# A change to a kernel

A Trainium2 kernel in Tile for eight cores. Each change is traced through the code before it is run; then its result is given, and at the end why.

## The inputs

From the reference program:

~~~python
kernel_name = 'mk_adj_preln_d2_adj_512_702b9b'
_drawn_inputs = setup_float32
def setup_float32(seed: int = 0):
    np.random.seed(seed)
    _w = jnp.asarray
    def _rec_inputs():
        import jax
        import jax.numpy as jnp
        _gk = jax.random.key(0)
        x = -0.0002928 + 1 * jax.random.normal(jax.random.fold_in(_gk, 1), (4096, 512), jnp.float32)
        _w = (1.0 + jnp.arange(4096, dtype=jnp.float32)) ** -0.5
        _w = _w / _w.mean()
        _pij = jnp.clip(0.00195312 * _w[:, None] * _w[None, :], 0.0, 1.0)
        _a = jax.random.uniform(jax.random.fold_in(_gk, 2), (4096, 4096)) < _pij
        _af = _a.astype(jnp.float32)
        adj = _af
        return x, adj
    x, adj = _rec_inputs()
    def _L0_gnn_setup():
        import jax, jax.numpy as jnp
        import numpy as np
        N = 8192
        D_IN = 512
        D_OUT = 512
        NEG_BIG = -9000000000000000.0
        key = jax.random.key(0)
        kx, ka, kw, kb, kn, ke = jax.random.split(key, 6)
        x = jax.random.normal(kx, (N, D_IN), dtype=jnp.float32)
        adj = (jax.random.uniform(ka, (N, N)) > 0.9).astype(jnp.float32)
        stdv = 1.0 / np.sqrt(D_OUT)
        weight = jax.random.uniform(kw, (D_IN, D_OUT), minval=-stdv, maxval=stdv, dtype=jnp.float32)
        bias = jax.random.uniform(kb, (D_OUT,), minval=-stdv, maxval=stdv, dtype=jnp.float32)
        node_w = jax.random.uniform(kn, (D_IN, 1), minval=-1.0, maxval=1.0, dtype=jnp.float32)
        stdv_e = 1.0 / np.sqrt(D_IN)
        edge_w = jax.random.uniform(ke, (D_IN, D_IN), minval=-stdv_e, maxval=stdv_e, dtype=jnp.float32)
        return {'x': x, 'adj': adj, 'weight': weight, 'bias': bias, 'node_w': node_w, 'edge_w': edge_w}
    _L0_gnn_all = _L0_gnn_setup()
    _L0_gnn_in = {k: v for k, v in _L0_gnn_all.items() if k in ('weight', 'bias', 'node_w', 'edge_w', )}
    del _L0_gnn_all
    def _L1_gnn_setup():
        import jax, jax.numpy as jnp
        import numpy as np
        key = jax.random.key(0)
        k1, k2, k3 = jax.random.split(key, 3)
        N, D_in, D_out = (8192, 512, 512)
        features = jax.random.normal(k1, (N, D_in), dtype=jnp.float32)
        adj = jax.random.uniform(k2, (N, N), dtype=jnp.float32)
        limit = float(np.sqrt(6.0 / (D_in + D_out)))
        weight = jax.random.uniform(k3, (D_in, D_out), dtype=jnp.float32, minval=-limit, maxval=limit)
        return {'features': features, 'adj': adj, 'weight': weight}
    _L1_gnn_all = _L1_gnn_setup()
    _L1_gnn_in = {k: v for k, v in _L1_gnn_all.items() if k in ('weight', )}
    del _L1_gnn_all
    return {
        "x": x,
        "adj": adj,
        "L0_gnn_weight": _L0_gnn_in["weight"],
        "L0_gnn_bias": _L0_gnn_in["bias"],
        "L0_gnn_node_w": _L0_gnn_in["node_w"],
        "L0_gnn_edge_w": _L0_gnn_in["edge_w"],
        "L1_gnn_weight": _L1_gnn_in["weight"],
    }
def setup_float32(seed=0):
    import zlib
    import numpy as np
    out = dict(_drawn_inputs(seed))
    spreads = {}
    factors = {'L0_gnn_weight': 29.767, 'L0_gnn_node_w': 28.863, 'L0_gnn_edge_w': 35.327}
    for name, (base, spread) in spreads.items():
        noise = np.random.default_rng([zlib.crc32(name.encode()), seed]).standard_normal(out[name].shape)
        drawn = base * np.exp(spread * noise) if base else spread * noise
        out[name] = jnp.asarray(drawn.astype(out[name].dtype))
    for name, factor in factors.items():
        out[name] = (out[name] * factor).astype(out[name].dtype)
    return out
def setup_inputs():
    return {k: jnp.asarray(v).astype(jnp.bfloat16) for k, v in setup_float32(0).items()}
~~~

## The kernel

This version passes the check below.

~~~python
from contextlib import ExitStack
from concourse import mybir
BF = mybir.dt.bfloat16
F32 = mybir.dt.float32
I32 = mybir.dt.int32
PE = mybir.EngineType.PE
ALU = mybir.AluOpType
ACT = mybir.ActivationFunctionType
AX = mybir.AxisListType
ALL = [list(range(8))]
def input_shard_spec():
    cores = ("core_a", "core_b", "hbm")
    return {"x": (cores, None), "adj": (cores, None)}
def kernel(tc, ins, outs):
    with ExitStack() as ctx:
        _kernel(ctx, tc, ins, outs[0])
def _kernel(ctx, tc, ins, out):
    nc = tc.nc
    x, adj = ins["x"], ins["adj"]
    w0, b0 = ins["L0_gnn_weight"], ins["L0_gnn_bias"]
    nw, ew, w1 = ins["L0_gnn_node_w"], ins["L0_gnn_edge_w"], ins["L1_gnn_weight"]
    big = ctx.enter_context(tc.sbuf_pool(name="big", bufs=1))
    wk = ctx.enter_context(tc.sbuf_pool(name="wk", bufs=1))
    ps = ctx.enter_context(tc.psum_pool(name="ps", bufs=1))
    ctx.enter_context(tc.manual_schedule(engines={PE, mybir.EngineType.Activation, mybir.EngineType.DVE, mybir.EngineType.SP}))
    g1 = [big.tile([128, 2, 8, 512], BF, name=f"g1_{b}") for b in range(2)]
    g2 = [big.tile([128, 8, 512], BF, name=f"g2_{t}") for t in range(4)]
    lg_all = big.tile([128, 8, 4], F32, name="lg_all")
    adjT = [big.tile([128, 16, 4, 32], F32, name=f"adjT{t}") for t in range(4)]
    adjn = [big.tile([128, 4, 1024], BF, name=f"adjn{t}") for t in range(4)]
    xt = [big.tile([128, 512], BF, name=f"xt{t}") for t in range(4)]
    x1s = [big.tile([128, 512], F32, name=f"x1_{t}") for t in range(4)]
    hhT = [big.tile([128, 4, 128], BF, name=f"hhT{t}") for t in range(4)]
    nwb = big.tile([128, 512], BF, name="nwb")
    bb = big.tile([128, 512], BF, name="bb")
    idf = big.tile([128, 128], F32, name="idf")
    sel = big.tile([128, 4, 32], F32, name="sel")
    grp = big.tile([128, 4], F32, name="grp")
    ones = big.tile([128, 128], F32, name="ones")
    eps = big.tile([128, 1], F32, name="eps")
    lg = big.tile([128, 4], F32, name="lg")
    att = big.tile([128, 4], F32, name="att")
    nd = big.tile([128, 64], F32, name="nd")
    rsum = [big.tile([128, 4], F32, name=f"rsum{t}") for t in range(4)]
    def piece(t):
        return g1[t // 2][:, t % 2]
    def wload(w, nm, *deps):
        t = wk.tile([128, 2, 2, 512], BF, name=nm, tag="w", bufs=2)
        after(nc.sync.dma_start(out=t[:], in_=w.rearrange("(kb p e) n -> p kb e n", p=128, e=2)), *deps)
        return t
    def after(later, *insts):
        for i in insts:
            tc.add_manual_dep(later.ins, i.ins.name, mybir.DependencyInfo(
                mybir.DependencyClass.Sync, mybir.DependencyReason.DATA), reason="order of use")
        return later
    adjr = adj.rearrange("(b g i e) j -> b e i g j", g=4, i=32, e=2)
    def adj_load(t, *insts):
        for q in range(4):
            after(nc.sync.dma_start(out=adjn[t][q * 32:(q + 1) * 32],
                                    in_=adjr[t // 2, t % 2][:, :, q * 1024:(q + 1) * 1024]), *insts)
    xr = x.rearrange("(b p e) f -> b e p f", p=128, e=2)
    for t in range(4):
        nc.sync.dma_start(out=xt[t][:], in_=xr[t // 2, t % 2])
        if t == 1:
            ewt = wload(ew, "ewt")
    adj_load(0)
    zero = wk.tile([128, 1024], F32, name="mk", tag="mk", bufs=6)
    nc.vector.memset(zero[:, 0:256], 0.0)
    nc.vector.memset(eps[:], 1e-5)
    nc.scalar.activation(nd[:, 0:1], eps[:], ACT.Sqrt)
    nc.gpsimd.memset(idf[:], 0.0)
    nc.gpsimd.affine_select(out=idf[:], in_=idf[:], compare_op=ALU.not_equal, fill=1.0, base=0,
                            pattern=[[-1, 128]], channel_multiplier=1)
    nc.gpsimd.memset(ones[:], 1.0)
    warm = ps.tile([128, 512], F32, name="warm", tag="acc", bufs=3)
    for i in range(9):
        nc.tensor.matmul(warm[:], zero[:].bitcast(BF)[:, 0:128], zero[:].bitcast(BF)[:, 0:512], start=True, stop=True)
    def stats(src):
        st = wk.tile([128, 6], F32, name="st", tag="st", bufs=4)
        mv = wk.tile([128, 2], F32, name="mv", tag="mv", bufs=6)
        rs = wk.tile([128, 2], F32, name="rs", tag="rs", bufs=6)
        nc.vector.bn_stats(st[:], src)
        nc.vector.bn_aggr(mv[:], st[:])
        nc.scalar.activation(rs[:, 1:2], mv[:, 1:2], ACT.Sqrt, bias=eps[:], scale=1.0)
        return mv, rs
    def normed(src, mv, rs):
        nc.vector.reciprocal(rs[:, 0:1], rs[:, 1:2])
        n = wk.tile([128, 512], BF, name="n", tag="n", bufs=2)
        nc.vector.tensor_scalar(n[:], src, mv[:, 0:1], rs[:, 0:1], ALU.subtract, ALU.mult)
        return n
    def transposed(n):
        pt = ps.tile([128, 2, 128], F32, name="pt", tag="tr", bufs=2)
        for kb in range(2):
            nc.tensor.transpose(pt[:, kb], n[:].bitcast(F32)[:, kb * 128:(kb + 1) * 128], idf[:])
        return pt
    def relu_of(pt):
        hT = wk.tile([128, 512], BF, name="hT", tag="hT", bufs=4)
        nc.vector.tensor_scalar(hT[:], pt[:].rearrange("p a b -> p (a b)").bitcast(BF), 0.0, None, ALU.max)
        return hT[:].rearrange("p (kb i e) -> p kb i e", e=2, kb=2)
    def rows_matmul(hT, w):
        pm = ps.tile([128, 512], F32, name="pm", tag="s", bufs=3)
        for k in range(4):
            nc.tensor.matmul(pm[:], hT[:, k // 2, :, k % 2], w[:, k // 2, k % 2], start=(k == 0), stop=(k == 3))
        o = wk.tile([128, 512], BF, name="o", tag="o", bufs=4)
        return o, nc.scalar.activation(o[:], pm[:], ACT.Copy)
    def send(c, dst, src, sem):
        inc = c.remote_dma_broadcast_einops(dst, src, remote_sem=sem, repeat="R p f -> S p R f")
        c.wait_inc(sem, inc, acquire=[dst])
    def send_chunks(c, dst, src, sem):
        inc = c.remote_dma_broadcast_einops(dst, src, remote_sem=sem, repeat="R (s u) f -> S (R u) s f",
                                            sizes={"u": 16})
        c.wait_inc(sem, inc, acquire=[dst])
    def adj_prep(t, g):
        nc.vector.transpose(adjT[t][:, :, g], adjn[t][:, g].bitcast(F32).rearrange("p (r m u) -> p m r u", r=2, u=16))
        nc.vector.tensor_scalar(adjn[t][:, g], adjn[t][:, g], 0.0, -9e15, ALU.is_le, ALU.mult)
    masked = {}
    cmax = {}
    nmx = {}
    def natural(ap, b):
        return ap.rearrange("p (r b j e) -> p b r j e", r=2, b=2, e=2)[:, b]
    def score(t, g, b):
        if t not in cmax:
            cmax[t] = wk.tile([128, 4, 2], F32, name="cmax", tag="cmax", bufs=2)
        if (t, g) not in masked:
            masked[t, g] = wk.tile([128, 1024], F32, name="mk", tag="mk", bufs=6)
        pm = ps.tile([128, 2, 2, 128], F32, name="pm", tag="s", bufs=3)
        for k in range(4):
            for q in range(4):
                nc.tensor.matmul(pm[q * 32:(q + 1) * 32], hhT[t][:, k, g * 32:(g + 1) * 32],
                                 g1[b][:, :, 2 * q:2 * q + 2, k * 128:(k + 1) * 128], start=(k == 0), stop=(k == 3))
        nc.vector.tensor_tensor_reduce(
            natural(masked[t, g][:], b), pm[:].rearrange("p e r j -> p r j e"), natural(adjn[t][:, g], b),
            1.0, -3.0e38, ALU.add, ALU.max, cmax[t][:, g, b:b + 1])
    mx = {}
    def row_max(t):
        mx[t] = wk.tile([128, 4], F32, name="mx", tag="mx", bufs=2)
        nc.vector.tensor_reduce(mx[t][:], cmax[t][:], AX.X, ALU.max, negate=True)
    mq = {}
    def row_max_quadrants(t):
        pq = ps.tile([128, 2, 128], F32, name="pq", tag="tr", bufs=2)
        nc.tensor.transpose(pq[0:4, 0], mx[t][:], idf[:])
        mq[t] = wk.tile([4, 32], F32, name="mq", tag="mq", bufs=2)
        nc.vector.tensor_reduce(mq[t][:], pq[0:4, 0].rearrange("g (q i) -> g i q", q=4), AX.X, ALU.min)
    def exps(t):
        mr = wk.tile([4, 4, 32], F32, name="mr", tag="mr", bufs=1)
        nc.scalar.activation(mr[:], mq[t][:].unsqueeze(1).to_broadcast([4, 4, 32]), ACT.Copy)
        pq = ps.tile([128, 2, 128], F32, name="pq", tag="tr", bufs=2)
        nc.tensor.transpose(pq[:, 0, 0:4], mr[:].rearrange("g q i -> g (q i)"), idf[0:4, 0:4])
        nmx[t] = wk.tile([128, 4], F32, name="nmx", tag="nmx", bufs=2)
        nc.scalar.activation(nmx[t][:], pq[:, 0, 0:4], ACT.Copy)
        for g in range(4):
            nc.scalar.activation(adjn[t][:, g], masked[t, g][:], ACT.Exp, bias=nmx[t][:, g:g + 1], scale=1.0,
                                 accum_out=rsum[t][:, g:g + 1])
    PT = {}
    accs = {}
    def att_transpose(t, g):
        if t not in PT:
            PT[t] = wk.tile([128, 16, 4, 32], F32, name="PT", tag="PT", bufs=2)
        nc.vector.transpose(PT[t][:, :, g], adjn[t][:, g].bitcast(F32).rearrange("p (r m u) -> p m r u", r=2, u=16))
    def half(T, b):
        return T[:].bitcast(BF)[:, b * 8:b * 8 + 8]
    def att_mult(t, b):
        nc.vector.tensor_tensor(half(PT[t], b), half(PT[t], b), half(adjT[t], b), ALU.mult)
    def lhs(T, m, e):
        return T[:].bitcast(BF).rearrange("p m g (i e) -> p m e g i", e=2)[:, m, e]
    def attend(t, b, ss=range(8)):
        if b == 0 and ss[0] == 0:
            accs[t] = ps.tile([128, 512], F32, name="acc", tag="acc", bufs=3)
        for s in ss:
            for e in range(2):
                nc.tensor.matmul(accs[t][:], lhs(PT[t], b * 8 + s, e), g2[2 * b + e][:, s],
                                 start=(b == 0 and s == 0 and e == 0), stop=(b == 1 and s == 7 and e == 1))
    lgf = lg_all[:].rearrange("p a b -> p (a b)")
    def node_max():
        nc.vector.tensor_reduce(nd[:, 4:5], lgf, AX.X, ALU.max)
        p1 = ps.tile([128, 512], F32, name="p1", tag="s", bufs=3)
        nc.tensor.transpose(p1[0:1, 0:128], nd[:, 4:5], idf[:])
        nc.vector.tensor_reduce(nd[0:1, 0:1], p1[0:1, 0:128], AX.X, ALU.max, negate=True)
    def node_exp():
        p2 = ps.tile([128, 512], F32, name="p2", tag="s", bufs=3)
        nc.tensor.matmul(p2[:, 0:1], ones[0:1, :], nd[0:1, 0:1], start=True, stop=True)
        nc.vector.tensor_copy(nd[:, 1:2], p2[:, 0:1])
        nc.scalar.activation(nd[:, 16:48], lgf, ACT.Exp, bias=nd[:, 1:2], scale=1.0, accum_out=nd[:, 2:3])
        nc.scalar.activation(nd[:, 8:12], lg[:], ACT.Exp, bias=nd[:, 1:2], scale=1.0)
    def node_sum():
        p3 = ps.tile([128, 512], F32, name="p3", tag="s", bufs=3)
        nc.tensor.matmul(p3[:, 0:1], ones[:], nd[:, 2:3], start=True, stop=True)
        nc.vector.reciprocal(nd[:, 3:4], p3[:, 0:1])
        nc.vector.tensor_scalar(att[:], nd[:, 8:12], nd[:, 3:4], None, ALU.mult)
    scl = {}
    def scales(t):
        p4 = ps.tile([128, 2, 128], F32, name="p4", tag="tr", bufs=2)
        nc.tensor.matmul(p4[:, 0, 0:4], sel[:].rearrange("p q i -> p (q i)"), rsum[t][:], start=True, stop=True)
        w = wk.tile([128, 8], F32, name="sc", tag="sc", bufs=4)
        nc.vector.tensor_tensor_reduce(w[:, 0:4], p4[:, 0, 0:4], grp[:], 1.0, 0.0, ALU.mult, ALU.add, w[:, 4:5])
        nc.vector.reciprocal(w[:, 5:6], w[:, 4:5])
        nc.vector.tensor_tensor(w[:, 6:7], w[:, 5:6], att[:, t:t + 1], ALU.mult)
        scl[t] = w[:, 6:7]
    h2n, h2T = {}, {}
    def close0(t):
        nc.vector.scalar_tensor_tensor(x1s[t][:], accs[t][:], scl[t], x1s[t][:], ALU.mult, ALU.add)
        mv, rs = stats(x1s[t][:])
        h2n[t] = normed(x1s[t][:], mv, rs)
    def close0_transpose(t):
        h2T[t] = relu_of(transposed(h2n[t]))
    def close0_send(t):
        o, _ = rows_matmul(h2T[t], w1t)
        send_chunks(c, piece(t), o[:], c.sems[t])
    def layer1(t, pcs, first, last, tag="acc"):
        if first:
            accs[t] = ps.tile([128, 512], F32, name="acc", tag=tag, bufs=3)
        todo = [(pc, s) for pc in pcs for s in range(8)]
        for i, (pc, s) in enumerate(todo):
            nc.tensor.matmul(accs[t][:], lhs(adjT[t], pc // 2 * 8 + s, pc % 2), piece(pc)[:, s],
                             start=(first and i == 0), stop=(last and i == len(todo) - 1))
    outr = out.rearrange("(c b p e) f -> b e p c f", p=128, e=2, c=8)
    def close1(t):
        o = wk.tile([128, 512], BF, name="o", tag="o", bufs=4)
        nc.vector.scalar_tensor_tensor(o[:], accs[t][:], 0.0, x1s[t][:], ALU.max, ALU.add)
        send(c, g2[t][:], o[:], c.sems[t])
        nc.sync.dma_start(out=outr[t // 2, t % 2], in_=g2[t][:])
    cc = tc.collective(replica_groups=ALL, shared_outs=[g[:] for g in g1 + g2] + [lg_all[:]], sems=9)
    c = cc.__enter__()
    s1 = c.sems
    hTs, ev, sev = [], [], []
    def head(t):
        pm = ps.tile([128, 4, 128], F32, name="pm", tag="s", bufs=3)
        for kc in range(4):
            for k in range(4):
                nc.tensor.matmul(pm[:, kc], ewt[:, k // 2, k % 2, kc * 128:(kc + 1) * 128],
                                 hTs[t][:, k // 2, :, k % 2], start=(k == 0), stop=(k == 3))
        ev.append(nc.scalar.activation(hhT[t][:], pm[:], ACT.Copy))
        send(c, piece(t), hhT[t][:].rearrange("p a b -> p (a b)"), s1[t])
    def support(t):
        o, e = rows_matmul(hTs[t], w0t)
        sev.append(e)
        send_chunks(c, g2[t][:], o[:], s1[4 + t])
    st = {0: stats(xt[0][:]), 1: stats(xt[1][:])}
    for t in range(4):
        n = normed(xt[t][:], *st[t])
        if t < 2:
            st[t + 2] = stats(xt[t + 2][:])
        hTs.append(relu_of(transposed(n)))
        head(t)
    w0t = wload(w0, "w0t", ev[0])
    adj_load(1, ev[3])
    for g in range(4):
        adj_prep(0, g)
    support(0)
    support(1)
    nc.sync.dma_start(out=nwb[:], in_=nw[:, :].rearrange("k o -> (o k)").unsqueeze(0).to_broadcast([128, 512]))
    nc.sync.dma_start(out=bb[:], in_=b0[:].unsqueeze(0).to_broadcast([128, 512]))
    for t in range(4):
        nb = wk.tile([128, 1], F32, name="nb", tag="nb", bufs=2)
        mv, rs = st[t]
        nc.vector.scalar_tensor_tensor(nb[:], mv[:, 0:1], -1.0, rs[:, 0:1], ALU.mult, ALU.mult)
        if t % 2 == 0:
            hf2 = wk.tile([128, 1024], F32, name="mk", tag="mk", bufs=6)
        hf = hf2[:, t % 2 * 512:t % 2 * 512 + 512]
        nc.scalar.activation(hf, xt[t][:], ACT.Relu, bias=nb[:], scale=rs[:, 0:1])
        nc.vector.tensor_tensor_reduce(hf, hf, nwb[:], 1.0, 0.0, ALU.mult, ALU.add, lg[:, t:t + 1])
        nc.gpsimd.tensor_tensor(x1s[t][:], xt[t][:], bb[:], ALU.add)
    send(c, lg_all[:], lg[:], s1[8])
    nc.vector.tensor_reduce(sel[:, 0], idf[:].rearrange("p (q i) -> p i q", q=4), AX.X, ALU.add)
    for q in range(1, 4):
        nc.vector.tensor_copy(sel[:, q], sel[:, 0])
    nc.vector.tensor_reduce(grp[:], idf[:].rearrange("p (q i) -> p q i", q=4), AX.X, ALU.add)
    for g in range(4):
        score(0, g, 0)
    support(2)
    adj_load(2, sev[0])
    support(3)
    adj_load(3, sev[3])
    w1t = wload(w1, "w1t", sev[3])
    cc.__exit__(None, None, None)
    for g in range(4):
        score(0, g, 1)
    row_max(0)
    for t in range(1, 4):
        for g in range(4):
            adj_prep(t, g)
            score(t, g, 0)
            if g == 0:
                row_max_quadrants(t - 1)
            score(t, g, 1)
            if g == 0:
                exps(t - 1)
            if t == 3:
                att_transpose(0, g)
                if g == 3:
                    att_mult(0, 0)
        row_max(t)
    att_mult(0, 1)
    attend(0, 0, range(0, 2))
    row_max_quadrants(3)
    attend(0, 0, range(2, 4))
    exps(3)
    cc = tc.collective(replica_groups=ALL, shared_outs=[g[:] for g in g1], sems=4)
    c = cc.__enter__()
    for g in range(4):
        att_transpose(1, g)
    attend(0, 0, range(4, 8))
    node_max()
    attend(0, 1, range(0, 3))
    node_exp()
    attend(0, 1, range(3, 6))
    node_sum()
    scales(0)
    att_mult(1, 0)
    att_mult(1, 1)
    attend(0, 1, range(6, 8))
    for t in range(1, 4):
        close0(t - 1)
        if t < 3:
            for g in range(4):
                att_transpose(t + 1, g)
            att_mult(t + 1, 0)
            att_mult(t + 1, 1)
        attend(t, 0)
        close0_transpose(t - 1)
        attend(t, 1, range(0, 2))
        close0_send(t - 1)
        attend(t, 1, range(2, 6))
        scales(t)
        attend(t, 1, range(6, 8))
    close0(3)
    layer1(0, (0, 1), True, False)
    close0_transpose(3)
    layer1(1, (0,), True, False)
    close0_send(3)
    cc.__exit__(None, None, None)
    layer1(1, (1,), False, False)
    layer1(2, (0, 1), True, False, "s")
    cc = tc.collective(replica_groups=ALL, shared_outs=[g[:] for g in g2], sems=4)
    c = cc.__enter__()
    layer1(0, (2, 3), False, True)
    close1(0)
    layer1(1, (2, 3), False, True)
    close1(1)
    layer1(2, (2, 3), False, True)
    close1(2)
    layer1(3, (0, 1, 2, 3), True, True)
    close1(3)
    cc.__exit__(None, None, None)
~~~

## The check

Each version is built for the chip and then run in the instruction-level simulator with its race detector on. The run must end, and the outputs must be finite and agree with the reference within bounds. A version can fail by a data race, a semaphore race, a deadlock, NaN or inf, wrong values, a read of memory that it has not written, or a refusal by the build. The simulator fills memory that was never written with NaN and refuses most reads of bytes that still belong to an earlier tile. Tile gives a tile its slot at its first write; tiles of one tag take their slots in the order in which the code first writes them, while other ready work may be reordered; a deadlock over slots is found when the kernel is built.

## Change 1, to the kernel above

~~~diff
--- before.py
+++ after.py
@@ -3,7 +3,6 @@
 BF = mybir.dt.bfloat16
 F32 = mybir.dt.float32
 I32 = mybir.dt.int32
-PE = mybir.EngineType.PE
 ALU = mybir.AluOpType
 ACT = mybir.ActivationFunctionType
 AX = mybir.AxisListType
@@ -22,7 +21,7 @@
     big = ctx.enter_context(tc.sbuf_pool(name="big", bufs=1))
     wk = ctx.enter_context(tc.sbuf_pool(name="wk", bufs=1))
     ps = ctx.enter_context(tc.psum_pool(name="ps", bufs=1))
-    ctx.enter_context(tc.manual_schedule(engines={PE, mybir.EngineType.Activation, mybir.EngineType.DVE, mybir.EngineType.SP}))
+    ctx.enter_context(tc.manual_schedule(engines=None))
     g1 = [big.tile([128, 2, 8, 512], BF, name=f"g1_{b}") for b in range(2)]
     g2 = [big.tile([128, 8, 512], BF, name=f"g2_{t}") for t in range(4)]
     lg_all = big.tile([128, 8, 4], F32, name="lg_all")
@@ -35,13 +34,13 @@
     bb = big.tile([128, 512], BF, name="bb")
     idf = big.tile([128, 128], F32, name="idf")
     sel = big.tile([128, 4, 32], F32, name="sel")
-    grp = big.tile([128, 4], F32, name="grp")
+    grp = big.tile([128, 4, 2], F32, name="grp")
     ones = big.tile([128, 128], F32, name="ones")
     eps = big.tile([128, 1], F32, name="eps")
     lg = big.tile([128, 4], F32, name="lg")
     att = big.tile([128, 4], F32, name="att")
     nd = big.tile([128, 64], F32, name="nd")
-    rsum = [big.tile([128, 4], F32, name=f"rsum{t}") for t in range(4)]
+    rsum = [big.tile([128, 4, 2], F32, name=f"rsum{t}") for t in range(4)]
     def piece(t):
         return g1[t // 2][:, t % 2]
     def wload(w, nm, *deps):
@@ -54,17 +53,19 @@
                 mybir.DependencyClass.Sync, mybir.DependencyReason.DATA), reason="order of use")
         return later
     adjr = adj.rearrange("(b g i e) j -> b e i g j", g=4, i=32, e=2)
-    def adj_load(t, *insts):
+    def adj_load(t, gs, *insts):
         for q in range(4):
-            after(nc.sync.dma_start(out=adjn[t][q * 32:(q + 1) * 32],
-                                    in_=adjr[t // 2, t % 2][:, :, q * 1024:(q + 1) * 1024]), *insts)
+            after(nc.sync.dma_start(out=adjn[t][q * 32:(q + 1) * 32, gs],
+                                    in_=adjr[t // 2, t % 2][:, gs, q * 1024:(q + 1) * 1024]), *insts)
     xr = x.rearrange("(b p e) f -> b e p f", p=128, e=2)
     for t in range(4):
         nc.sync.dma_start(out=xt[t][:], in_=xr[t // 2, t % 2])
         if t == 1:
             ewt = wload(ew, "ewt")
-    adj_load(0)
-    zero = wk.tile([128, 1024], F32, name="mk", tag="mk", bufs=6)
+    w0t = wload(w0, "w0t")
+    nc.sync.dma_start(out=nwb[:], in_=nw[:, :].rearrange("k o -> (o k)").unsqueeze(0).to_broadcast([128, 512]))
+    adj_load(0, slice(0, 2))
+    zero = wk.tile([128, 512], F32, name="mk", tag="mk", bufs=12)
     nc.vector.memset(zero[:, 0:256], 0.0)
     nc.vector.memset(eps[:], 1e-5)
     nc.scalar.activation(nd[:, 0:1], eps[:], ACT.Sqrt)
@@ -72,6 +73,11 @@
     nc.gpsimd.affine_select(out=idf[:], in_=idf[:], compare_op=ALU.not_equal, fill=1.0, base=0,
                             pattern=[[-1, 128]], channel_multiplier=1)
     nc.gpsimd.memset(ones[:], 1.0)
+    nc.vector.tensor_reduce(sel[:, 0], idf[:].rearrange("p (q i) -> p i q", q=4), AX.X, ALU.add)
+    for q in range(1, 4):
+        nc.vector.tensor_copy(sel[:, q], sel[:, 0])
+    for b in range(2):
+        nc.vector.tensor_reduce(grp[:, :, b], idf[:].rearrange("p (q i) -> p q i", q=4), AX.X, ALU.add)
     warm = ps.tile([128, 512], F32, name="warm", tag="acc", bufs=3)
     for i in range(9):
         nc.tensor.matmul(warm[:], zero[:].bitcast(BF)[:, 0:128], zero[:].bitcast(BF)[:, 0:512], start=True, stop=True)
@@ -112,45 +118,41 @@
         c.wait_inc(sem, inc, acquire=[dst])
     def adj_prep(t, g):
         nc.vector.transpose(adjT[t][:, :, g], adjn[t][:, g].bitcast(F32).rearrange("p (r m u) -> p m r u", r=2, u=16))
-        nc.vector.tensor_scalar(adjn[t][:, g], adjn[t][:, g], 0.0, -9e15, ALU.is_le, ALU.mult)
-    masked = {}
-    cmax = {}
-    nmx = {}
+        eng = nc.vector if t < 2 else nc.gpsimd
+        eng.tensor_scalar(adjn[t][:, g], adjn[t][:, g], 0.0, -9e15, ALU.is_le, ALU.mult)
+    masked, cmax, mx, nmx = {}, {}, {}, {}
     def natural(ap, b):
-        return ap.rearrange("p (r b j e) -> p b r j e", r=2, b=2, e=2)[:, b]
+        return ap.rearrange("p (r b f) -> p b r f", r=2, b=2)[:, b]
     def score(t, g, b):
         if t not in cmax:
             cmax[t] = wk.tile([128, 4, 2], F32, name="cmax", tag="cmax", bufs=2)
-        if (t, g) not in masked:
-            masked[t, g] = wk.tile([128, 1024], F32, name="mk", tag="mk", bufs=6)
+        mk = masked[t, g, b] = wk.tile([128, 512], F32, name="mk", tag="mk", bufs=12)
         pm = ps.tile([128, 2, 2, 128], F32, name="pm", tag="s", bufs=3)
         for k in range(4):
             for q in range(4):
                 nc.tensor.matmul(pm[q * 32:(q + 1) * 32], hhT[t][:, k, g * 32:(g + 1) * 32],
                                  g1[b][:, :, 2 * q:2 * q + 2, k * 128:(k + 1) * 128], start=(k == 0), stop=(k == 3))
         nc.vector.tensor_tensor_reduce(
-            natural(masked[t, g][:], b), pm[:].rearrange("p e r j -> p r j e"), natural(adjn[t][:, g], b),
+            mk[:].rearrange("p (r j e) -> p r j e", r=2, e=2), pm[:].rearrange("p e r j -> p r j e"),
+            natural(adjn[t][:, g], b).rearrange("p r (j e) -> p r j e", e=2),
             1.0, -3.0e38, ALU.add, ALU.max, cmax[t][:, g, b:b + 1])
-    mx = {}
     def row_max(t):
-        mx[t] = wk.tile([128, 4], F32, name="mx", tag="mx", bufs=2)
-        nc.vector.tensor_reduce(mx[t][:], cmax[t][:], AX.X, ALU.max, negate=True)
-    mq = {}
-    def row_max_quadrants(t):
-        pq = ps.tile([128, 2, 128], F32, name="pq", tag="tr", bufs=2)
-        nc.tensor.transpose(pq[0:4, 0], mx[t][:], idf[:])
-        mq[t] = wk.tile([4, 32], F32, name="mq", tag="mq", bufs=2)
-        nc.vector.tensor_reduce(mq[t][:], pq[0:4, 0].rearrange("g (q i) -> g i q", q=4), AX.X, ALU.min)
+        m = wk.tile([128, 4], F32, name="mx", tag="mx", bufs=2)
+        nc.vector.tensor_reduce(m[:], cmax[t][:], AX.X, ALU.max, negate=True)
+        mx[t] = wk.tile([32, 4, 4], F32, name="mq", tag="mq", bufs=2)
+        for q in range(4):
+            nc.scalar.activation(mx[t][:, q], m[q * 32:(q + 1) * 32], ACT.Copy)
     def exps(t):
-        mr = wk.tile([4, 4, 32], F32, name="mr", tag="mr", bufs=1)
-        nc.scalar.activation(mr[:], mq[t][:].unsqueeze(1).to_broadcast([4, 4, 32]), ACT.Copy)
-        pq = ps.tile([128, 2, 128], F32, name="pq", tag="tr", bufs=2)
-        nc.tensor.transpose(pq[:, 0, 0:4], mr[:].rearrange("g q i -> g (q i)"), idf[0:4, 0:4])
+        m = wk.tile([32, 4], F32, name="mr", tag="mr", bufs=2)
+        nc.vector.tensor_reduce(m[:], mx[t][:].rearrange("p q g -> p g q"), AX.X, ALU.min)
         nmx[t] = wk.tile([128, 4], F32, name="nmx", tag="nmx", bufs=2)
-        nc.scalar.activation(nmx[t][:], pq[:, 0, 0:4], ACT.Copy)
-        for g in range(4):
-            nc.scalar.activation(adjn[t][:, g], masked[t, g][:], ACT.Exp, bias=nmx[t][:, g:g + 1], scale=1.0,
-                                 accum_out=rsum[t][:, g:g + 1])
+        for q in range(4):
+            nc.scalar.activation(nmx[t][q * 32:(q + 1) * 32], m[:], ACT.Copy)
+        for b in range(2):
+            for g in range(4):
+                nc.scalar.activation(natural(adjn[t][:, g], b), masked[t, g, b][:].rearrange("p (r f) -> p r f", r=2),
+                                     ACT.Exp, bias=nmx[t][:, g:g + 1], scale=1.0,
+                                     accum_out=rsum[t][:, g, b:b + 1])
     PT = {}
     accs = {}
     def att_transpose(t, g):
@@ -173,34 +175,39 @@
     lgf = lg_all[:].rearrange("p a b -> p (a b)")
     def node_max():
         nc.vector.tensor_reduce(nd[:, 4:5], lgf, AX.X, ALU.max)
-        p1 = ps.tile([128, 512], F32, name="p1", tag="s", bufs=3)
+        p1 = ps.tile([128, 256], F32, name="p1", tag="tr", bufs=2)
         nc.tensor.transpose(p1[0:1, 0:128], nd[:, 4:5], idf[:])
         nc.vector.tensor_reduce(nd[0:1, 0:1], p1[0:1, 0:128], AX.X, ALU.max, negate=True)
     def node_exp():
-        p2 = ps.tile([128, 512], F32, name="p2", tag="s", bufs=3)
+        p2 = ps.tile([128, 256], F32, name="p2", tag="tr", bufs=2)
         nc.tensor.matmul(p2[:, 0:1], ones[0:1, :], nd[0:1, 0:1], start=True, stop=True)
         nc.vector.tensor_copy(nd[:, 1:2], p2[:, 0:1])
         nc.scalar.activation(nd[:, 16:48], lgf, ACT.Exp, bias=nd[:, 1:2], scale=1.0, accum_out=nd[:, 2:3])
         nc.scalar.activation(nd[:, 8:12], lg[:], ACT.Exp, bias=nd[:, 1:2], scale=1.0)
     def node_sum():
-        p3 = ps.tile([128, 512], F32, name="p3", tag="s", bufs=3)
+        p3 = ps.tile([128, 256], F32, name="p3", tag="tr", bufs=2)
         nc.tensor.matmul(p3[:, 0:1], ones[:], nd[:, 2:3], start=True, stop=True)
         nc.vector.reciprocal(nd[:, 3:4], p3[:, 0:1])
         nc.vector.tensor_scalar(att[:], nd[:, 8:12], nd[:, 3:4], None, ALU.mult)
     scl = {}
     def scales(t):
         p4 = ps.tile([128, 2, 128], F32, name="p4", tag="tr", bufs=2)
-        nc.tensor.matmul(p4[:, 0, 0:4], sel[:].rearrange("p q i -> p (q i)"), rsum[t][:], start=True, stop=True)
-        w = wk.tile([128, 8], F32, name="sc", tag="sc", bufs=4)
-        nc.vector.tensor_tensor_reduce(w[:, 0:4], p4[:, 0, 0:4], grp[:], 1.0, 0.0, ALU.mult, ALU.add, w[:, 4:5])
-        nc.vector.reciprocal(w[:, 5:6], w[:, 4:5])
-        nc.vector.tensor_tensor(w[:, 6:7], w[:, 5:6], att[:, t:t + 1], ALU.mult)
-        scl[t] = w[:, 6:7]
+        nc.tensor.matmul(p4[:, 0, 0:8], sel[:].rearrange("p q i -> p (q i)"), rsum[t][:].rearrange("p g b -> p (g b)"),
+                         start=True, stop=True)
+        w = wk.tile([128, 12], F32, name="sc", tag="sc", bufs=4)
+        nc.vector.tensor_tensor_reduce(w[:, 0:8], p4[:, 0, 0:8], grp[:].rearrange("p g b -> p (g b)"), 1.0, 0.0,
+                                       ALU.mult, ALU.add, w[:, 8:9])
+        nc.vector.reciprocal(w[:, 9:10], w[:, 8:9])
+        nc.vector.tensor_tensor(w[:, 10:11], w[:, 9:10], att[:, t:t + 1], ALU.mult)
+        scl[t] = w[:, 10:11]
     h2n, h2T = {}, {}
+    st = {}
     def close0(t):
         nc.vector.scalar_tensor_tensor(x1s[t][:], accs[t][:], scl[t], x1s[t][:], ALU.mult, ALU.add)
-        mv, rs = stats(x1s[t][:])
-        h2n[t] = normed(x1s[t][:], mv, rs)
+    def close0_norm(t):
+        st[t] = stats(x1s[t][:])
+    def close0_normed(t):
+        h2n[t] = normed(x1s[t][:], *st[t])
     def close0_transpose(t):
         h2T[t] = relu_of(transposed(h2n[t]))
     def close0_send(t):
@@ -235,95 +242,146 @@
         o, e = rows_matmul(hTs[t], w0t)
         sev.append(e)
         send_chunks(c, g2[t][:], o[:], s1[4 + t])
-    st = {0: stats(xt[0][:]), 1: stats(xt[1][:])}
+    pts, ns = [], []
+    st[0] = stats(xt[0][:])
+    st[1] = stats(xt[1][:])
+    ns.append(normed(xt[0][:], *st[0]))
+    pts.append(transposed(ns[0]))
+    st[2] = stats(xt[2][:])
+    ns.append(normed(xt[1][:], *st[1]))
+    pts.append(transposed(ns[1]))
+    hTs.append(relu_of(pts[0]))
+    head(0)
+    st[3] = stats(xt[3][:])
+    hTs.append(relu_of(pts[1]))
+    ns.append(normed(xt[2][:], *st[2]))
+    pts.append(transposed(ns[2]))
+    head(1)
+    ns.append(normed(xt[3][:], *st[3]))
+    hTs.append(relu_of(pts[2]))
+    pts.append(transposed(ns[3]))
+    head(2)
+    hTs.append(relu_of(pts[3]))
+    head(3)
+    adj_load(0, slice(2, 4), ev[1])
+    adj_load(1, slice(0, 4), ev[1])
+    nbs, hfs = [], []
     for t in range(4):
-        n = normed(xt[t][:], *st[t])
-        if t < 2:
-            st[t + 2] = stats(xt[t + 2][:])
-        hTs.append(relu_of(transposed(n)))
-        head(t)
-    w0t = wload(w0, "w0t", ev[0])
-    adj_load(1, ev[3])
-    for g in range(4):
-        adj_prep(0, g)
-    support(0)
-    support(1)
-    nc.sync.dma_start(out=nwb[:], in_=nw[:, :].rearrange("k o -> (o k)").unsqueeze(0).to_broadcast([128, 512]))
+        mv, rs = st[t]
+        nbs.append(wk.tile([128, 1], F32, name="nb", tag="nb", bufs=4))
+        nc.vector.scalar_tensor_tensor(nbs[t][:], mv[:, 0:1], -1.0, rs[:, 0:1], ALU.mult, ALU.mult)
+    adj_prep(0, 0)
+    adj_prep(0, 1)
+    for t in range(4):
+        support(t)
+        hfs.append(wk.tile([128, 512], F32, name="mk", tag="mk", bufs=12))
+        nc.scalar.activation(hfs[t][:], xt[t][:], ACT.Relu, bias=nbs[t][:], scale=st[t][1][:, 0:1])
+        nc.vector.tensor_tensor_reduce(hfs[t][:], hfs[t][:], nwb[:], 1.0, 0.0, ALU.mult, ALU.add, lg[:, t:t + 1])
+    send(c, lg_all[:], lg[:], s1[8])
     nc.sync.dma_start(out=bb[:], in_=b0[:].unsqueeze(0).to_broadcast([128, 512]))
-    for t in range(4):
-        nb = wk.tile([128, 1], F32, name="nb", tag="nb", bufs=2)
-        mv, rs = st[t]
-        nc.vector.scalar_tensor_tensor(nb[:], mv[:, 0:1], -1.0, rs[:, 0:1], ALU.mult, ALU.mult)
-        if t % 2 == 0:
-            hf2 = wk.tile([128, 1024], F32, name="mk", tag="mk", bufs=6)
-        hf = hf2[:, t % 2 * 512:t % 2 * 512 + 512]
-        nc.scalar.activation(hf, xt[t][:], ACT.Relu, bias=nb[:], scale=rs[:, 0:1])
-        nc.vector.tensor_tensor_reduce(hf, hf, nwb[:], 1.0, 0.0, ALU.mult, ALU.add, lg[:, t:t + 1])
-        nc.gpsimd.tensor_tensor(x1s[t][:], xt[t][:], bb[:], ALU.add)
-    send(c, lg_all[:], lg[:], s1[8])
-    nc.vector.tensor_reduce(sel[:, 0], idf[:].rearrange("p (q i) -> p i q", q=4), AX.X, ALU.add)
-    for q in range(1, 4):
-        nc.vector.tensor_copy(sel[:, q], sel[:, 0])
-    nc.vector.tensor_reduce(grp[:], idf[:].rearrange("p (q i) -> p q i", q=4), AX.X, ALU.add)
-    for g in range(4):
-        score(0, g, 0)
-    support(2)
-    adj_load(2, sev[0])
-    support(3)
-    adj_load(3, sev[3])
+    adj_load(2, slice(0, 4), sev[1])
+    adj_load(3, slice(0, 4), sev[3])
     w1t = wload(w1, "w1t", sev[3])
     cc.__exit__(None, None, None)
+    for t in range(4):
+        nc.gpsimd.tensor_tensor(x1s[t][:], xt[t][:], bb[:], ALU.add)
+    for t in range(2):
+        for g in range(4):
+            if t or g >= 2:
+                adj_prep(t, g)
+            score(t, g, 0)
     for g in range(4):
         score(0, g, 1)
     row_max(0)
-    for t in range(1, 4):
+    for g in range(4):
+        score(1, g, 1)
+        if g == 0:
+            exps(0)
+    row_max(1)
+    def PTs(t):
         for g in range(4):
-            adj_prep(t, g)
-            score(t, g, 0)
-            if g == 0:
-                row_max_quadrants(t - 1)
-            score(t, g, 1)
-            if g == 0:
-                exps(t - 1)
-            if t == 3:
-                att_transpose(0, g)
-                if g == 3:
-                    att_mult(0, 0)
-        row_max(t)
+            att_transpose(t, g)
+    adj_prep(2, 0)
+    score(2, 0, 0)
+    exps(1)
+    score(2, 0, 1)
+    adj_prep(2, 1)
+    score(2, 1, 0)
+    score(2, 1, 1)
+    adj_prep(2, 2)
+    PTs(0)
+    att_mult(0, 0)
+    score(2, 2, 0)
+    adj_prep(2, 3)
+    score(2, 2, 1)
+    score(2, 3, 0)
+    attend(0, 0)
     att_mult(0, 1)
-    attend(0, 0, range(0, 2))
-    row_max_quadrants(3)
-    attend(0, 0, range(2, 4))
+    score(2, 3, 1)
+    row_max(2)
+    adj_prep(3, 0)
+    score(3, 0, 0)
+    exps(2)
+    node_max()
+    score(3, 0, 1)
+    attend(0, 1, range(0, 4))
+    node_exp()
+    adj_prep(3, 1)
+    score(3, 1, 0)
+    score(3, 1, 1)
+    PTs(1)
+    attend(0, 1, range(4, 8))
+    node_sum()
+    att_mult(1, 0)
+    adj_prep(3, 2)
+    score(3, 2, 0)
+    score(3, 2, 1)
+    att_mult(1, 1)
+    attend(1, 0, range(0, 4))
+    scales(0)
+    adj_prep(3, 3)
+    score(3, 3, 0)
+    score(3, 3, 1)
+    row_max(3)
+    close0(0)
+    attend(1, 0, range(4, 8))
     exps(3)
     cc = tc.collective(replica_groups=ALL, shared_outs=[g[:] for g in g1], sems=4)
     c = cc.__enter__()
-    for g in range(4):
-        att_transpose(1, g)
-    attend(0, 0, range(4, 8))
-    node_max()
-    attend(0, 1, range(0, 3))
-    node_exp()
-    attend(0, 1, range(3, 6))
-    node_sum()
-    scales(0)
-    att_mult(1, 0)
-    att_mult(1, 1)
-    attend(0, 1, range(6, 8))
-    for t in range(1, 4):
-        close0(t - 1)
-        if t < 3:
-            for g in range(4):
-                att_transpose(t + 1, g)
-            att_mult(t + 1, 0)
-            att_mult(t + 1, 1)
-        attend(t, 0)
-        close0_transpose(t - 1)
-        attend(t, 1, range(0, 2))
-        close0_send(t - 1)
-        attend(t, 1, range(2, 6))
-        scales(t)
-        attend(t, 1, range(6, 8))
+    PTs(2)
+    attend(1, 1)
+    att_mult(2, 0)
+    att_mult(2, 1)
+    scales(1)
+    close0(1)
+    close0_norm(0)
+    attend(2, 0)
+    close0_normed(0)
+    close0_norm(1)
+    close0_normed(1)
+    close0_transpose(0)
+    PTs(3)
+    att_mult(3, 0)
+    att_mult(3, 1)
+    attend(2, 1, range(0, 3))
+    close0_send(0)
+    close0_transpose(1)
+    attend(2, 1, range(3, 6))
+    close0_send(1)
+    scales(2)
+    attend(2, 1, range(6, 8))
+    close0(2)
+    close0_norm(2)
+    close0_normed(2)
+    attend(3, 0)
+    close0_transpose(2)
+    scales(3)
+    attend(3, 1, range(0, 3))
+    close0_send(2)
+    attend(3, 1, range(3, 8))
     close0(3)
+    close0_norm(3)
+    close0_normed(3)
     layer1(0, (0, 1), True, False)
     close0_transpose(3)
     layer1(1, (0,), True, False)
~~~

### Trace

1. The diff, hunk by hunk.
   - `PE` is dropped, and `manual_schedule(engines=...)` goes from {PE, Activation, DVE, SP} to `None`.
   - `grp` and `rsum[t]` become [128,4,2].
   - `adj_load` takes a slice `gs` of the g axis.
   - `w0t` and `nwb` load earlier. Tag "mk" goes from 6 slots of [128,1024] F32 to 12 of [128,512]. `sel` and `grp` are built at the start.
   - `adj_prep` uses `nc.gpsimd` for t >= 2. `natural` yields halves without the (j e) split. `score` allocates one "mk" tile per (t,g,b). `row_max` and `exps` swap PE transposes for partition-shifted ACT copies.
   - `node_*` PSUM tiles move from tag "s" to "tr". `scales` uses 8 columns. `close0` is split into three.
   - The head, score, attend and close sequences are reordered, with `nb` at 4 slots.

2. PSUM space. Each tile takes one bank: "acc" 3, "s" 3, "tr" 2, which is 8. `p1`, `p2` and `p3` at [128,256] F32 are 1 KiB and fit the "tr" bank. The sum equals the 8 banks that the Trainium skill's PSUM page gives.

3. SBUF space is close, so bytes per partition, in 32-byte units.
   - big: g1 32768, g2 32768, adjT 32768, adjn 32768, xt 4096, x1s 8192, hhT 4096, nwb and bb 2048, idf, sel and ones 1536, lg_all 128, nd 256, rsum 128, and grp, eps, lg and att 128. Sum 151680.
   - wk: w 8192, mk 24576, st 128, mv 192, rs 192, n 2048, hT 4096, o 4096, cmax 64, mx 64, mq 128, mr 64, nmx 64, PT 16384, sc 256, nb 128. Sum 60672.
   - Total 212352, against about 208 KiB in the Trainium skill's SBUF page. The old sum was 384 bytes more (mq 256, mr 512, sc 128, nb 64), so space closes.

4. Load slices. `adjn[t][q * 32:(q + 1) * 32, gs]` is [32, len, 1024], and `adjr[...][:, gs, ...]` has axes i, g, j, so the shapes agree. `adj_load(0, slice(0, 2))` fills g 0 and 1 before `adj_prep(0, 0)` and `adj_prep(0, 1)`. `adj_load(0, slice(2, 4), ev[1])` is issued before `adj_prep(0, 2)`. Written before read.

5. Head sequence. "tr" has two slots: `pts[0]` and `pts[1]` hold both, and `hTs.append(relu_of(pts[0]))` precedes `pts.append(transposed(ns[2]))`. For `pts[3]`, `relu_of(pts[1])` has also gone by. `n` has two slots: `normed(xt[2])` follows the transpose of `ns[0]`. `st[t]` lives in 6-slot tags and `rs[:, 0:1]` is written by `normed` before `hfs` reads it. `w0t` takes the second "w" slot; `w1t` needs `ewt` released, which happens after `head(3)`. No hold-up here.

6. Row maximum. Do the new [32,4,4] tiles carry the right bytes? ACT copies `m[q * 32:(q + 1) * 32]` into `mx[t][:, q]`, 32 partitions starting at a quadrant. `exps` reduces `p g q` over q by `min` of negated maxima, then copies to four quadrants of `nmx[t]`. The result is the negated maximum over all quadrants, as before. `accum_out=rsum[t][:, g, b:b + 1]` fills all 8 columns that `scales` reads, and `grp[:, :, b]` masks both b. The arithmetic closes.

7. Layout of `natural`. For `masked` the new tile holds (r, j, e) for one b; `natural(adjn, b)` is (r, f) with f = (j e), 2 × 256 elements = 512. `Exp` reads `p (r f)` and writes the matching view. Same element order, so this closes.

8. Slots of "mk": 12. First writes in code order are `zero` as number 0; `hfs[0..3]` as 1 to 4; `score(0,g,0)` as 5 to 8; `score(1,g,0)` as 9 to 12; `score(0,g,1)` as 13 to 16; `score(1,0,1)` as 17. `zero` and the four `hfs` have their last readers (`warm` matmuls, the `lg` reductions) early, so numbers 12 to 16 get their slots. Just before number 17 the live tiles are `masked[0,g,0]` (4), `masked[1,g,0]` (4) and `masked[0,g,1]` (4): 12 of 12.

9. What frees one for number 17? The only readers of `masked[0, g, b]` are the `ACT.Exp` activations in `exps(0)`. The loop reads `score(1, g, 1)` and then `if g == 0: exps(0)`, so the release is written after the request. `masked[1,g,0]` is freed only by `exps(1)`, later still.

10. Does `exps(0)` get ahead on other engines? Its first instruction is on DVE: `nc.vector.tensor_reduce(m[:], mx[t][:].rearrange("p q g -> p g q"), AX.X, ALU.min)`. ACT copies `m` to `nmx[0]`, and each `Exp` needs `bias=nmx[t][:, g:g + 1]`. The first write of number 17 is also on DVE, the `nc.vector.tensor_tensor_reduce` of `score(1, 0, 1)`, and precedes that reduce in the code. With DVE in written order the cycle is: the score reduction waits for a slot, the slot for `Exp`, `Exp` for `nmx[0]`, `nmx[0]` for the `min` reduce, and that reduce sits behind the score reduction. With DVE in written order, nothing overtakes.

11. Does `engines=None` keep DVE in written order? The printed lines do not define `None`. Read as "no restriction on the list", it means every engine, and the fine interleaving of the new tail only makes sense under written order. If it instead left all engines to the scheduler, the `min` reduce could be moved forward and the cycle would open. That is the one doubt.

12. Was the old layout clear of this? There 6 slots held `masked[0,0..3]` and `masked[1,0]`, five live tiles, when `exps(0)` came; `masked[1,1]` was the sixth. The old order had room. The new one splits each tile in two and runs `score(1,g,0)` ahead of `score(0,g,1)`, so it needs 13.

13. Later "mk" places. `score(2,0,0)` comes with `masked[1]` (8 tiles) live, 9 in all. At `exps(2)`, `masked[2]` is 8 plus `masked[3,0,0]`. Both fit; only number 17 does not.

14. Remaining tags. `PTs(2)` reuses the slot of `PT[0]` after `attend(0, 1, range(4, 8))`, and `PTs(3)` that of `PT[1]` after `attend(1, 1)`. "acc" for `accs[3]` takes the slot of `accs[0]`, closed by `close0(0)`. `n` for `normed(2)` follows `close0_transpose(0)`. All in order.

15. GpSimd work. `x1s` adds and the `tensor_scalar` of t = 2 and 3 use SBUF only, which the PSUM rule of the Trainium skill allows. `close0(0)` reads `x1s[0]` long after its add.

16. Weighing. The only fault found is the slot cycle at `score(1, 0, 1)`: 12 live tiles, a 13th asked for on DVE ahead of the DVE instruction that starts the release. With written order it holds on every run and is met at the build. The doubt is the meaning of `None`. The forecast is a deadlock over "mk" slots.

Verdict before the run: it deadlocks (chance of passing: 12 in 100).

### Result

The version deadlocked.

~~~text
concourse.bass_interp.DeadlockException: Deadlock detected!
Tile mk_657 (needed by I-675, InstCustomDveAnt from kernel.py::135) is waiting for a slot of tag 'mk' (without tag= or offset=, a tile's tag is its name) of pool 'wk' (bufs=12); all of that tag's slots are held by mk_409, mk_428, mk_449, mk_470, mk_492, mk_513, mk_534, mk_555, mk_574, mk_593, mk_612, mk_631.
Tile pm_730 (needed by I-731, InstMatmult from kernel.py::133) is waiting for a slot of tag 's' of pool 'ps' (bufs=3); all of that tag's slots are held by pm_658, pm_692, pm_711.
If the tiles on a line above must be live at the same time, raise bufs= for their tag or give some of them another tag.
Core 0, ins I-677, InstTensorReduce from kernel.py::147 deadlocked waiting for instruction I-675, InstCustomDveAnt from kernel.py::135 to start in instruction I-677
Core 0, ins I-679, InstActivation from kernel.py::150 deadlocked waiting for instruction I-677, InstTensorReduce from kernel.py::147 to complete in instruction I-679
Core 0, ins I-680, InstActivation from kernel.py::150 deadlocked waiting for instruction I-677, InstTensorReduce from kernel.py::147 to complete in instruction I-680
Core 0, ins I-680, InstActivation from kernel.py::150 deadlocked waiting for instruction I-679, InstActivation from kernel.py::150 to start in instruction I-680
Core 0, ins I-681, InstActivation from kernel.py::150 deadlocked waiting for instruction I-680, InstActivation from kernel.py::150 to start in instruction I-681
Core 0, ins I-683, InstActivation from kernel.py::153 deadlocked waiting for instruction I-680, InstActivation from kernel.py::150 to complete in instruction I-683
Core 0, ins I-683, InstActivation from kernel.py::153 deadlocked waiting f
~~~

## Trying a fix

Steps 8 to 10 found this fault: mk_657, needed by I-675 of `score(1, 0, 1)`, is the 13th live tile; I-677, the `min` reduce of `exps(0)`, waits behind it. A 13th slot adds 2048 bytes where about 500 are free, so `exps(0)` must come first.

~~~diff
--- before.py
+++ after.py
@@ -295,7 +295,7 @@
     row_max(0)
     for g in range(4):
-        score(1, g, 1)
         if g == 0:
             exps(0)
+        score(1, g, 1)
     row_max(1)
     def PTs(t):
~~~

`exps(0)` needs only `row_max(0)` and the eight finished tiles of `masked[0]`, so its `Exp` activations release slots without any later score. `score(1, 0, 1)` then gets one, and `pm_730` follows. Live "mk" tiles afterwards peak at 9 at `exps(1)` and at `exps(2)`. Space is unchanged. The tail's "PT", "tr" and "acc" slots recount cleanly; the remaining risk is a hidden fault in the reordered collectives or the GpSimd work, which never ran to the end. Chance of passing: 86 in 100.

The patched version passed the check.

The run confirms that the order was the only fault that the check meets; the patched version was not run on a chip. It cures the fault and keeps the change. It gives up only the reduction of `score(1, 0, 1)` ahead of the `min` reduce. The cause's "so `exps(0)` must come first" is too strong: by the count, moving `score(1, 3, 0)` behind `exps(0)` would also leave a slot. All 12 slots are still held when the patched `exps(0)` comes; the peak of 9 that the try names holds for the lines after it.

## Why change 1 failed

The deciding rule, from the message and the code: with DVE in written order, an instruction that waits for a slot holds back every later DVE instruction, the one that starts that slot's release included. Before the change, six full-width slots with only five tiles live when `exps(0)` came protected these lines.

On a chip. The build stops while the instructions are being ordered, so no program exists and nothing reaches a chip.

The trace in hindsight. The forecast was right, and steps 8 to 10 decided it. Step 11 left the meaning of `engines=None` as a guess; the message's wait of one DVE instruction for another to start shows that DVE kept written order here. The step 12 recount also holds. The passing run of the patched version shows no second fault behind the first, as steps 13 and 14 had counted.

To carry over. When a change splits a tile into smaller ones under one tag and reorders its writers, count the live tiles at each first write. Where the count exceeds the slots, check that no instruction that a release needs waits for that write, whether by its place on an in-order engine or through the results of other instructions.
